# A change to a kernel

A Trainium2 kernel in raw Bass. Each change is traced through the code before it is run; then its result is given, and at the end why.

## The inputs

From the reference program:

~~~python
kernel_name = 'mk_lm_tower_d2_tok_ids512_r4_5a3b27'
~~~

The reference program's inputs, by name, type and shape:

~~~text
x: int32 [1, 2048]
L0_tok_conv_w: float32 [128, 8000, 3]
L0_attn_g: float32 [128]
L0_attn_W1: float32 [128, 128]
L0_attn_b1: float32 [128]
L0_attn_W2: float32 [128, 128]
L0_attn_b2: float32 [128]
L0_attn_dw_w: float32 [128, 128, 9]
L0_attn_dw_b: float32 [128]
L0_attn_pw_w: float32 [128, 128, 1]
L0_attn_pw_b: float32 [128]
L0_attn_Wi: float32 [128, 128]
L0_attn_bi: float32 [128]
L0_attn_Wr: float32 [128, 128]
L0_attn_br: float32 [128]
L0_attn_lam: float32 [128]
L0_attn_Wm1: float32 [128, 512]
L0_attn_bm1: float32 [512]
L0_attn_Wm2: float32 [512, 128]
L0_attn_bm2: float32 [128]
L0_ffn_Wg: float32 [128, 8]
L0_ffn_W1: float32 [8, 128, 128]
L0_ffn_b1: float32 [8, 128]
L0_ffn_W2: float32 [8, 128, 128]
L0_ffn_b2: float32 [8, 128]
L0_ffn_gamma: float32 [8, 128]
L0_ffn_beta: float32 [8, 128]
L1_attn_A: float32 [64, 64]
L1_attn_Bm: float32 [64, 128]
L1_attn_Cm: float32 [128, 64]
L1_attn_Dm: float32 [128, 128]
L1_attn_Wi: float32 [128, 128]
L1_attn_bi: float32 [128]
L1_attn_Wo: float32 [128, 128]
L1_attn_bo: float32 [128]
L1_attn_gamma: float32 [128]
L1_attn_beta: float32 [128]
L1_ffn_gate_w: float32 [16, 128]
L1_ffn_re_w1: float32 [16, 128, 512]
L1_ffn_re_b1: float32 [16, 512]
L1_ffn_re_w2: float32 [16, 512, 128]
L1_ffn_re_b2: float32 [16, 128]
L1_ffn_se_w1: float32 [2, 128, 512]
L1_ffn_se_b1: float32 [2, 512]
L1_ffn_se_w2: float32 [2, 512, 128]
L1_ffn_se_b2: float32 [2, 128]
~~~

## The kernel

This version passes the check below. Parts that the changes do not touch are left out, as marked.

~~~python
from contextlib import ExitStack
import concourse.bass as bass
from concourse import mybir
F32 = mybir.dt.float32
I32 = mybir.dt.int32
BF16 = mybir.dt.bfloat16
U32 = mybir.dt.uint32
ALU = mybir.AluOpType
ACT = mybir.ActivationFunctionType
AX = mybir.AxisListType
P = 128
T = 2048
NT = T // P
GT = 4
NG = NT // GT
GC = GT * P
TAPS0 = 3
K = 9
HALO = K // 2
MULT = 4
E0 = 8
E1 = 16
TOP1 = 4
SHARED = 2
ES = E1 + SHARED
FC = 4
NS = 64
LN_EPS = 1e-5
RMS_EPS = 1e-6
SQD = float(P) ** 0.5
SCAN_LEVELS = 7
POW_LEVELS = 4 + SCAN_LEVELS - 1
COLS = ["g", "b1", "b2", "dw_b", "pw_b", "bi", "br", "lam", "bm1_0", "bm1_1", "bm1_2", "bm1_3",
        "gamma", "beta"] + [f"moe_b1_{e}" for e in range(E0)]
ROW_BM2, ROW_BI, ROW_BO, ROW_B2, ROW_GAMMA = 0, 1, 2, 3, 3 + E0
ROWS = 3 + 2 * E0
FH = FC * P
XRING = 8
NACC = 4
RT = -(-(T * TOP1 // P + E1 - 1) // XRING) * XRING
LEAD = 3
GLEAD = 5
R_COMB = P
RW = P + E1
class BankQueue:
    def __init__(self, nc, ctx, name, banks, keys):
        self.banks = banks
        self.at = {key: n for n, key in enumerate(keys)}
        assert len(self.at) == len(keys)
        self.filled = ctx.enter_context(nc.semaphore(f"{name}_filled"))
        self.emptied = ctx.enter_context(nc.semaphore(f"{name}_emptied"))
        self.issued = 0
    def fill(self, pe, key):
        n = self.at[key]
        assert n == self.issued, (key, n, self.issued)
        self.issued += 1
        if n >= 2:
            pe.wait_ge(self.emptied, n - 1)
        return self.banks[n % 2]
    def full(self, eng, key):
        n = self.at[key]
        eng.wait_ge(self.filled, n + 1)
        return self.banks[n % 2]
    def taken(self, eng, key):
        eng.wait_ge(self.emptied, self.at[key] + 1)
def lm_tower_kernel(nc, ids, table, consts, cols, rows, attn_w, dw_w, wm1, wm2, moe_wg, moe_w1, moe_w2,
                    moe_beta, ssm_a, ssm_bT, ssm_c, ssm_d, ssm_wiT, ssm_woT, gate_wT, ffn_w1, ffn_w2, ffn_b1, ffn_b2,
                    consts_bf, slot_consts, rows_dram, sums_dram, out):
    with ExitStack() as ctx:
        def sb(name, shape, dt=F32):
            return ctx.enter_context(nc.sbuf_tensor(f"sb_{name}", shape, dt))
        def sem(name):
            return ctx.enter_context(nc.semaphore(name))
# ... lines 74 to 95 left out
        b1T = sb("b1T", [P, ES * FC])
# ... lines 97 to 101 left out
        def column(name):
            n = COLS.index(name)
            return col[:, n:n + 1]
        def spread_row(at, n=1):
            return row[:, at * P:(at + n) * P]
        tok = sb("tok", [P, NT + 2], I32)
# ... lines 108 to 151 left out
        chosen = sb("chosen", [P, NT, E1], BF16)
        rank = area_st[:, TOP1 * NT * E1:(TOP1 + 1) * NT * E1].rearrange("p (i e) -> p i e", i=NT)
        cnt = sb("cnt", [P, 6, E1])
        cnt_i = sb("cnt_i", [P, E1], I32)
# ... lines 156 to 174 left out
        pst = ctx.enter_context(nc.psum_tensor("pst", [P, 8, GC], F32))
        bank = [pst[:, b, :] for b in range(8)]
        G, I = range(NG), range(NT)
        tr = BankQueue(nc, ctx, "transposed", bank[0:2],
                       [("xT_a", g) for g in G] + [("xT_b", g) for g in G] + [("xT_c", g) for g in G]
                       + [("combT0", g) for g in G] + [("xT_d", g) for g in G] + [("uT", g) for g in G]
                       + [("xT_e", g) for g in G] + [("list",)] + [("combT1", g) for g in G])
        ma = BankQueue(nc, ctx, "for_act", bank[2:4],
                       [("l2", g) for g in G] + [(w, c) for c in G for w in ("r", "i")]
                       + [("hid0", g, e) for g in G for e in range(E0)]
                       + [("hid1", g, e, f) for g in G for e in range(SHARED) for f in range(FC)])
        mv_keys = [("woC",), ("woD",)]
        for i in range(NT):
            mv_keys += [("q", i)] + ([("pow", i)] if i < POW_LEVELS else [])
        mv_keys += [("l1", g) for g in G] + [(w, c) for c in G for w in ("z", "lx")]
        mv_keys += [("wm1", g, m) for g in G for m in range(MULT)]
        mv_keys += [("state", i) for i in I] + [("carry", k) for k in range(SCAN_LEVELS)]
        mq = BankQueue(nc, ctx, "for_dve", bank[4:6], mv_keys)
        tm_keys = [("pT", g) for g in G] + [("out0", g) for g in G] + [("logit0", g) for g in G]
        tm_keys += [("beta0", g) for g in G] + [("y0", i, half) for i in I for half in range(2)]
        tm_keys += [("hm", g) for g in G] + [("y_ssm", g) for g in G] + [("logit1", g) for g in G]
        tm_keys += [("y1", 0), ("y1", 1), ("rank",), ("y1", 2), ("y1", 3)]
        tm_keys += [("b2", g) for g in G]
        tm = BankQueue(nc, ctx, "token_major", bank[6:8], tm_keys)
        ld_const = sem("ld_const")
        ld_ids = sem("ld_ids")
        ld_ssm = sem("ld_ssm")
        ld_attn = sem("ld_attn")
        ld_moe = sem("ld_moe")
        ld_rows = sem("ld_rows")
        ld_shared = sem("ld_shared")
        ld_w1 = sem("ld_w1")
        ld_w2 = sem("ld_w2")
        gathered_in = [sem(f"gathered_in{n}") for n in range(XRING)]
# ... lines 209 to 225 left out
        dma_started = sem("dma_started")
        hid1_used = sem("hid1_used")
        total_ready = sem("total_ready")
        emb = [sem(f"emb{g}") for g in G]
# ... lines 230 to 237 left out
        ix_ready = sem("ix_ready")
        decay_ready = sem("decay_ready")
        prod_ready = sem("prod_ready")
        x1_ready = sem("x1_ready")
        ssq_ready = sem("ssq_ready")
        base_ready = sem("base_ready")
        gelu_ready = sem("gelu_ready")
        hid_ready = sem("hid_ready")
        centered = sem("centered")
        exp0_ready = sem("exp0_ready")
        gate0_dve = sem("gate0_dve")
        comb0_ready = sem("comb0_ready")
        y0_ready = sem("y0_ready")
        sq0_ready = sem("sq0_ready")
        ss0_ready = sem("ss0_ready")
        sd0_ready = sem("sd0_ready")
        v0_ready = sem("v0_ready")
        moe_ready = sem("moe_ready")
        hb_ready = sem("hb_ready")
        h2_base = sem("h2_base")
        exp1_dve = sem("exp1_dve")
        exp1_act = sem("exp1_act")
        comb1_ready = sem("comb1_ready")
        acc_ready = sem("acc_ready")
        out_done = sem("out_done")
        X_A, X_B, X_C, X_D, X_U, X_E = (NG * n for n in range(6))
        V_A, V_C, V_D, V_U, V_E = (NG * n for n in range(5))
        hid0 = work[:, 0:2 * E0 * GC].rearrange("p (s e c) -> p s e c", s=2, e=E0)
        hidm = work[:, 0:2 * MULT * GC].rearrange("p (s e c) -> p s e c", s=2, e=MULT)
        hid1 = late[:].rearrange("p s (e c) -> p s e c", e=FC)
        YR = 8
        def y_of(n):
            return early[:, 0:2, :].rearrange("p a (n c) -> p (a n) c", c=GC)[:, n % YR, :]
        def z_of(n):
            return early[:, 2:4, :].rearrange("p a (n c) -> p (a n) c", c=GC)[:, n % YR, :]
# ... lines 273 to 275 left out
        def routed_steps(eng, step, lead=LEAD):
            full = (RT - GLEAD - 1) // XRING
            for u in range(-lead, XRING):
                step(u, 0)
            with eng.Fori(1, full) as k:
                for u in range(XRING):
                    step(u, k)
            for u in range(XRING * full, RT):
                step(u, 0)
        block = ctx.enter_context(nc.Block())
        @block.sync
        def _(sp):
# ... lines 288 to 300 left out
            for dst, src in ((w_g0, moe_wg), (w_e1, moe_w1), (w_e2, moe_w2), (w_beta, moe_beta),
                             (w_g1, gate_wT), (w_b2, ffn_b2)):
                sp.dma_start(dst[:], src).then_inc(ld_moe, 16)
            for dst, src in ((b1T, ffn_b1), (tri, consts_bf[:, 0:P]), (ones, consts_bf[:, P:2 * P])):
                sp.dma_start(dst[:], src).then_inc(ld_shared, 16)
            sp.wait_ge(blank_ready, 1)
            sp.wait_ge(x_ready, NG)
            sp.dma_start(rows_dram[T:T + P, :], blank[:]).then_inc(blank_stored, 16)
            for a in range(NACC):
                sp.dma_start(sums_dram[a].rearrange("(n p) c -> p n c", p=P),
                             blank[:, 0:P].unsqueeze(1).to_broadcast([P, NT + 1, P])).then_inc(blank_stored, 16)
            sp.wait_ge(tm.filled, tm.at[("y0", NT - 1, 1)] + 1)
            sp.dma_start(w_sh1[:], ffn_w1[:, E1:ES, :]).then_inc(ld_shared, 16)
            sp.dma_start(w_sh2[:], ffn_w2[:, E1:ES, :]).then_inc(ld_shared, 16)
            sp.dma_start(w_e2_all[:], ffn_w2[:, 0:E1, :].rearrange("p e f -> p (e f)")).then_inc(ld_w2, 16)
            sp.wait_ge(moe_ready, NT)
# ... lines 317 to 330 left out
        def _(pool):
            steps = [0]
            def link(ins):
                steps[0] += 1
                ins.then_inc(pool_step, 1)
                pool.wait_ge(pool_step, steps[0])
            nc.gpsimd.memset(blank[:], 0.0).then_inc(blank_ready, 1)
            link(nc.gpsimd.memset(gathered[:, NT + 1, :], 0.0))
            pool.wait_ge(ld_ids, 16)
            for j in range(NT + 2):
                n = P - 1 if j == NT + 1 else P
                g = max(0, min((j - 2) // GT, NG - 1))
                pool.indirect_dma_start(
                    out=gathered[0:n, j, :], out_offset=None, in_=table,
                    in_offset=bass.IndirectOffsetOnAxis(ap=tok[0:n, j:j + 1], axis=0)).then_inc(emb[g], 16)
            pool.wait_ge(ld_rows, 16)
            for g in G:
                s = slice(g * GT, (g + 1) * GT)
                pool.wait_ge(x1_ready, g + 1)
                link(nc.gpsimd.tensor_tensor(h[:, s, :], h[:, s, :], skip[:, s, :], ALU.add))
                nc.gpsimd.tensor_tensor(
                    h[:, s, :], h[:, s, :],
                    spread_row(ROW_BM2).unsqueeze(1).to_broadcast([P, GT, P]), ALU.add).then_inc(base_ready, 1)
            for n in range(2 * NT):
                pool.wait_ge(y0_ready, n + 1)
                if n >= YR:
                    pool.wait_ge(moe_ready, (n - YR) // 2 + 1)
                nc.gpsimd.tensor_tensor(z_of(n), y_of(n), spread_row(ROW_GAMMA + 4 * (n % 2), 4),
                                        ALU.mult).then_inc(v0_ready, 1)
            for g in G:
                s = slice(g * GT, (g + 1) * GT)
                pool.wait_ge(x_ready, X_D + g + 1)
                nc.gpsimd.tensor_tensor(
                    h[:, s, :], h[:, s, :],
                    spread_row(ROW_BO).unsqueeze(1).to_broadcast([P, GT, P]), ALU.add).then_inc(h2_base, 1)
            pool.wait_ge(pos_ready, 1)
            for i in I:
                if i >= 4:
                    pool.wait_ge(list_done, i - 3)
                for k in range(TOP1):
                    ins = nc.gpsimd.tensor_scalar(tile_hot[:, i % 4, k, :], tile_no, stile[:, k, i:i + 1],
                                                  id1[:, i:i + 1], ALU.is_equal, ALU.mult)
                ins.then_inc(tile_hot_ready, 1)
            pool.wait_ge(rows_stored, 16)
            pool.wait_ge(blank_stored, 16 * (1 + NACC))
            def gather_rows(n, k):
                pool.wait_ge(ids_ready, n + 1 + k * XRING)
                if n >= XRING or not isinstance(k, int):
                    pool.wait_ge(ry_emptied, n + 1 - XRING + k * XRING)
                pool.sem_inc(dma_started, 1)
                pool.indirect_dma_start(
                    out=xin[:, n % XRING, :], out_offset=None, in_=rows_dram,
                    in_offset=bass.IndirectOffsetOnAxis(ap=ids_in[:, n % XRING:n % XRING + 1], axis=0)
                    ).then_inc(gathered_in[n % XRING], 16)
            def add_rows(n, k):
                a = n % NACC
                pool.wait_ge(ry_emptied, n + 1 + k * XRING)
                if n >= NACC or not isinstance(k, int):
                    pool.wait_ge(summed[a], 16 * (n // NACC + k * (XRING // NACC)))
                pool.sem_inc(dma_started, 1)
                pool.indirect_dma_start(
                    out=sums_dram[a],
                    out_offset=bass.IndirectOffsetOnAxis(ap=ids_in[:, n % XRING:n % XRING + 1], axis=0),
                    in_=yout[:, a, :], in_offset=None, compute_op=ALU.add).then_inc(summed[a], 16)
            def step(s, k):
                if s + GLEAD < RT and s + GLEAD >= 0:
                    gather_rows(s + GLEAD, k)
                if s >= 0:
                    add_rows(s, k)
            routed_steps(pool, step, GLEAD)
        @block.scalar
        def _(act):
            def root(first, g):
                s = slice(g * GT, (g + 1) * GT)
                act.wait_ge(var_ready, first + g + 1)
                if first == V_A:
                    nc.scalar.activation(nrm[:, s], mv[:, s, 1], ACT.Sqrt, scale=float(P))
                nc.scalar.activation(std[:, s], mv[:, s, 1], ACT.Sqrt, bias=eps_ln).then_inc(std_ready, 1)
            def take_xT(key, g, scale=None, bias=None):
                src = tr.full(act, (key, g))
                dst = xT[:, g * GC:(g + 1) * GC]
                if scale is None:
                    nc.scalar.copy(dst, src).then_inc(tr.emptied, 1)
                elif bias is None:
                    nc.scalar.activation(dst, src, ACT.Copy, scale=scale).then_inc(tr.emptied, 1)
                else:
                    nc.scalar.activation(dst, src, ACT.Identity, scale=scale, bias=bias).then_inc(tr.emptied, 1)
            eps_ln = LN_EPS
            act.wait_ge(ld_const, 64)
# ... lines 420 to 427 left out
            for g in G:
                src = ma.full(act, ("l2", g))
                nc.scalar.activation(gl[:, g * GC:(g + 1) * GC], src, ACT.Gelu,
                                     bias=column("b2")).then_inc(ma.emptied, 1)
            for c in G:
                for key, dst, b in (("r", rg, "br"), ("i", ig, "bi")):
                    src = ma.full(act, (key, c))
                    nc.scalar.activation(dst[:, c * GC:(c + 1) * GC], src, ACT.Sigmoid,
                                         bias=column(b)).then_inc(ma.emptied, 1)
            ma.taken(act, ("i", NG - 1))
            act.wait_ge(lam_dve, 4)
            nc.scalar.activation(ra[:], rg[:], ACT.Exp, scale=lamv[:, 8:9]).then_inc(decay_ready, 1)
            nc.scalar.activation(rb[:], rg[:], ACT.Exp, scale=lamv[:, 9:10]).then_inc(decay_ready, 1)
            act.wait_ge(decay_ready, 2)
            nc.scalar.activation(rb[:], rb[:], ACT.Sqrt, scale=-1.0, bias=1.0).then_inc(decay_ready, 1)
            for g in G:
                act.wait_ge(x1_ready, g + 1)
# ... lines 445 to 453 left out
            for g in G:
                for m in range(MULT):
                    n = g * MULT + m
                    src = mq.full(act, ("wm1", g, m))
                    if n >= 2:
                        act.wait_ge(hid_ready, n - 1)
                    nc.scalar.activation(zc[:, n % 2, :], src, ACT.Gelu,
                                         bias=column(f"bm1_{m}")).then_inc(gelu_ready, 1)
            for g in G:
                root(V_C, g)
# ... lines 464 to 467 left out
            for g in G:
                src = tr.full(act, ("combT0", g))
                nc.scalar.copy(combT[0:E0, g * GC:(g + 1) * GC], src[0:E0, :]).then_inc(tr.emptied, 1)
            def hidden0(g):
                if g >= 2:
                    act.wait_ge(tm.filled, tm.at[("y0", (g - 1) * GT - 1, 1)] + 1)
                for e in range(E0):
                    src = ma.full(act, ("hid0", g, e))
                    nc.scalar.activation(hid0[:, g % 2, e, :], src, ACT.Relu,
                                         bias=column(f"moe_b1_{e}")).then_inc(ma.emptied, 1)
            def squares(i):
                for half in range(2):
                    act.wait_ge(y0_ready, 2 * i + half + 1)
                    y = y_of(2 * i + half)
                    for q in range(4):
                        e = 4 * half + q
                        ins = nc.scalar.activation(sq[:, half, q * P:(q + 1) * P], y[:, q * P:(q + 1) * P],
                                                   ACT.Square, accum_out=ss[:, i, e:e + 1])
                ins.then_inc(sq0_ready, 1)
                act.wait_ge(sq0_ready, i + 1)
                nc.scalar.activation(ss[:, i, :], ss[:, i, :], ACT.Sqrt, scale=1.0 / P,
                                     bias=eps_ln).then_inc(sd0_ready, 1)
            hidden0(0)
            for g in G:
                if g + 1 < NG:
                    hidden0(g + 1)
                for i in range(g * GT, (g + 1) * GT):
                    squares(i)
            for g in G:
                root(V_D, g)
            for g in G:
                take_xT("xT_d", g)
            for g in G:
                root(V_U, g)
            for g in G:
                take_xT("uT", g, scale=column("gamma"), bias=column("beta"))
            for g in G:
                root(V_E, g)
            for g in G:
                take_xT("xT_e", g)
            act.wait_ge(exp1_dve, 1)
            nc.scalar.activation(lg1[:], lg1[:], ACT.Exp).then_inc(exp1_act, 1)
            act.wait_ge(exp1_dve, 2)
            nc.scalar.activation(top[:, :, 0:TOP1], top[:, :, 0:TOP1], ACT.Exp).then_inc(exp1_act, 1)
            act.wait_ge(ld_shared, 80)
            for g in G:
                for e in range(SHARED):
                    n = g * SHARED + e
                    if g and e < SHARED - 1:
                        act.wait_ge(hid1_used, g)
                    elif g:
                        act.wait_ge(tm.filled, tm.at[("y1", g - 1)] + 1)
                    for f in range(FC):
                        b = (E1 + e) * FC + f
                        src = ma.full(act, ("hid1", g, e, f))
                        nc.scalar.activation(hid1[:, n % 2, f, :], src, ACT.Gelu,
                                             bias=b1T[:, b:b + 1]).then_inc(ma.emptied, 1)
            src = tr.full(act, ("list",))
            nc.scalar.copy(list_f[:], src[:, 0:RT]).then_inc(tr.emptied, 1)
            for g in G:
                src = tr.full(act, ("combT1", g))
                nc.scalar.copy(combT[:, g * GC:(g + 1) * GC], src[0:ES, :]).then_inc(tr.emptied, 1)
            act.wait_ge(slot_ready, 1)
            def step(s, k):
                n = s + 1
                if n < 0 or n >= RT:
                    return
                at = k * XRING + n
                act.wait_ge(rt_filled, at + 1)
                e = act.value_load(expert_of[0:1, bass.ds(at, 1)], min_val=0, max_val=E1 - 1)
                for f in range(FC):
                    ins = nc.scalar.activation(hT[:, n % 2, f, :], bank[4 + n % 2][:, f * P:(f + 1) * P],
                                               ACT.Gelu, bias=b1T[:, bass.ds(e * FC + f, 1)])
                ins.then_inc(rt_emptied, 1)
            routed_steps(act, step)
        @block.vector
        def _(dve):
            steps = [0]
            def mark(ins):
                steps[0] += 1
                ins.then_inc(dve_step, 1)
            def settle():
                dve.wait_ge(dve_step, steps[0])
            def link(ins):
                mark(ins)
                settle()
            def stats(src, g):
                for i in range(g * GT, (g + 1) * GT):
                    ins = nc.vector.bn_stats(bn[:, i, :], src[:, i, :])
                link(ins)
                for i in range(g * GT, (g + 1) * GT):
                    ins = nc.vector.bn_aggr(mv[:, i, :], bn[:, i, :])
                ins.then_inc(var_ready, 1)
            def normalise(src, dst, first, g, scale=None, signal=True):
                s = slice(g * GT, (g + 1) * GT)
                if scale is None:
                    dve.wait_ge(std_ready, first + g + 1)
                    link(nc.vector.reciprocal(rstd[:, s], std[:, s]))
                    scale = rstd
                for i in range(g * GT, (g + 1) * GT):
                    ins = nc.vector.tensor_scalar(dst[:, i, :], src[:, i, :], mv[:, i, 0:1],
                                                  scale[:, i:i + 1], ALU.subtract, ALU.mult)
                if signal:
                    ins.then_inc(x_ready, 1)
                else:
                    mark(ins)
            def copy_out(queue, key, dst, rows=P, width=GC):
                src = queue.full(dve, key)
                nc.vector.tensor_copy(dst, src[0:rows, 0:width]).then_inc(queue.emptied, 1)
            dve.wait_ge(ld_const, 64)
            mark(nc.vector.memset(lpad[:, 0:HALO], 0.0))
            mark(nc.vector.memset(lpad[:, HALO + T:], 0.0))
            mark(nc.vector.memset(carry[:, 0:1], 0.0))
            link(nc.vector.memset(comb[:, :, E1:ES], 1.0 / SHARED))
            dve.wait_ge(ld_const, 64)
            lam = column("lam")
# ... lines 584 to 670 left out
            for g in G:
                for m in range(MULT):
# ... lines 673 to 675 left out
                    if m == 0 and g >= 2:
                        dve.wait_ge(tm.filled, tm.at[("out0", g - 2)] + 1)
                    mark(nc.vector.scalar_tensor_tensor(
                        out=hidm[:, g % 2, m, :], in0=src, scalar=column(f"bm1_{m}"), in1=zc[:, n % 2, :],
# ... lines 680 to 683 left out
            for g in G:
                s = slice(g * GT, (g + 1) * GT)
                dve.wait_ge(base_ready, g + 1)
                src = tm.full(dve, ("out0", g)).rearrange("p (i f) -> p i f", i=GT)
                nc.vector.tensor_tensor(h[:, s, :], src, h[:, s, :], ALU.add).then_inc(tm.emptied, 1)
            dve.wait_ge(ld_moe, 96)
# ... lines 690 to 698 left out
            for g in G:
                tm.taken(dve, ("out0", g))
                stats(h, g)
            for g in G:
                normalise(h, xn, V_C, g)
            for g in G:
                src = tm.full(dve, ("logit0", g))[:, 0:GT * E0].rearrange("p (i e) -> p i e", i=GT)
                nc.vector.tensor_copy(lg0[:, g * GT:(g + 1) * GT, :], src).then_inc(tm.emptied, 1)
            tm.taken(dve, ("logit0", NG - 1))
            for i in I:
                mark(nc.vector.max(top[:, i, :], lg0[:, i, :]))
# ... lines 710 to 719 left out
            def one_hot(dst, tmp, k, weight, n, keep=None):
                out_ = dst if k == 0 else tmp
                io = iota[:, 0:n].unsqueeze(1).to_broadcast([P, NT, n])
                hit = out_ if keep is None else keep
                link(nc.vector.tensor_tensor(hit, io, topf[:, :, k:k + 1].to_broadcast([P, NT, n]), ALU.is_equal))
                link(nc.vector.tensor_tensor(out_, hit, weight.to_broadcast([P, NT, n]), ALU.mult))
                if k:
                    link(nc.vector.tensor_tensor(dst, dst, tmp, ALU.add))
            comb0 = comb[:, :, 0:E0]
            for k in range(2):
                one_hot(comb0, hot[:, :, 0:E0], k, sm[:, 2 + k, :].unsqueeze(2), E0)
            dve.sem_inc(comb0_ready, 1)
            for g in G:
                s = slice(g * GT, (g + 1) * GT)
                src = tm.full(dve, ("beta0", g)).rearrange("p (i f) -> p i f", i=GT)
                nc.vector.tensor_tensor(h[:, s, :], src, h[:, s, :], ALU.add).then_inc(tm.emptied, 1)
            tm.taken(dve, ("beta0", NG - 1))
            def take_y(n):
                if n >= YR:
                    dve.wait_ge(sd0_ready, (n - YR) // 2 + 1)
                    dve.wait_ge(v0_ready, n - YR + 1)
                src = tm.full(dve, ("y0", n // 2, n % 2))
                nc.vector.tensor_tensor(y_of(n), src, spread_row(ROW_B2 + 4 * (n % 2), 4),
                                        ALU.add).then_inc(tm.emptied, 1)
                tm.taken(dve, ("y0", n // 2, n % 2))
                dve.sem_inc(y0_ready, 1)
            def add_tiles(i):
                dve.wait_ge(sd0_ready, i + 2)
                dve.wait_ge(v0_ready, 2 * (i + 2))
                link(nc.vector.reciprocal(sc[:, i:i + 2, :], ss[:, i:i + 2, :]))
                link(nc.vector.tensor_tensor(sc[:, i:i + 2, :], sc[:, i:i + 2, :], comb[:, i:i + 2, 0:E0], ALU.mult))
                for e in range(E0):
                    for t in (i, i + 1):
                        z = z_of(2 * t + e // 4)[:, (e % 4) * P:(e % 4 + 1) * P]
                        if e:
                            dve.wait_ge(dve_step, steps[0] - 1)
                        mark(nc.vector.scalar_tensor_tensor(out=h[:, t, :], in0=z, scalar=sc[:, t, e:e + 1],
                                                            in1=h[:, t, :], op0=ALU.mult, op1=ALU.add))
                settle()
                dve.sem_inc(moe_ready, 2)
            for i in range(0, NT + 2, 2):
                if i < NT:
                    for n in range(2 * i, 2 * i + 4):
                        take_y(n)
                if i >= 2:
                    add_tiles(i - 2)
                    if i % GT == 0:
                        stats(h, i // GT - 1)
            for g in G:
                normalise(h, xn, V_D, g)
            for g in G:
                s = slice(g * GT, (g + 1) * GT)
                src = tm.full(dve, ("hm", g)).rearrange("p (i f) -> p i f", i=GT)
                nc.vector.tensor_tensor(skip[:, s, :], src,
                                        spread_row(ROW_BI).unsqueeze(1).to_broadcast([P, GT, P]),
                                        ALU.add).then_inc(tm.emptied, 1)
                tm.taken(dve, ("hm", g))
                stats(skip, g)
            for g in G:
                normalise(skip, xn, V_U, g)
# ... lines 780 to 783 left out
            settle()
            dve.sem_inc(gate0_dve, 1)
            for k in range(SCAN_LEVELS):
                w = P - 2 ** k
                src = mq.full(dve, ("carry", k))
                nc.vector.tensor_tensor(carry[:, 1 + 2 ** k:P + 1], carry[:, 1 + 2 ** k:P + 1],
                                        src[0:NS, 0:w], ALU.add).then_inc(mq.emptied, 1)
                mq.taken(dve, ("carry", k))
            for g in G:
                s = slice(g * GT, (g + 1) * GT)
                dve.wait_ge(h2_base, g + 1)
                src = tm.full(dve, ("y_ssm", g)).rearrange("p (i f) -> p i f", i=GT)
                nc.vector.tensor_tensor(h[:, s, :], src, h[:, s, :], ALU.add).then_inc(tm.emptied, 1)
                tm.taken(dve, ("y_ssm", g))
                stats(h, g)
            def take_shared(g):
                s = slice(g * GT, (g + 1) * GT)
                src = tm.full(dve, ("y1", g)).rearrange("p (i f) -> p i f", i=GT)
                nc.vector.scalar_tensor_tensor(out=h[:, s, :], in0=src, scalar=1.0 / SHARED, in1=h[:, s, :],
                                               op0=ALU.mult, op1=ALU.add).then_inc(tm.emptied, 1)
            for g in G:
                normalise(h, xn, V_E, g)
            for g in G:
                src = tm.full(dve, ("logit1", g))[:, 0:GT * E1].rearrange("p (i e) -> p i e", i=GT)
                nc.vector.tensor_copy(lg1[:, g * GT:(g + 1) * GT, :], src).then_inc(tm.emptied, 1)
            tm.taken(dve, ("logit1", NG - 1))
            link(nc.vector.tensor_reduce(sm[:, 0, :], lg1[:], AX.X, ALU.max))
            nc.vector.tensor_tensor(lg1[:], lg1[:], sm[:, 0, :].unsqueeze(2).to_broadcast([P, NT, E1]),
# ... lines 812 to 825 left out
            nc.vector.tensor_tensor(top[:, :, 0:TOP1], top[:, :, 0:TOP1],
                                    sm[:, 2, :].unsqueeze(2).to_broadcast([P, NT, TOP1]),
                                    ALU.subtract).then_inc(exp1_dve, 1)
            dve.wait_ge(exp1_act, 2)
            link(nc.vector.tensor_reduce(sm[:, 3, :], top[:, :, 0:TOP1], AX.X, ALU.add))
            link(nc.vector.reciprocal(sm[:, 3, :], sm[:, 3, :]))
            link(nc.vector.tensor_tensor(top[:, :, 0:TOP1], top[:, :, 0:TOP1],
                                         sm[:, 3, :].unsqueeze(2).to_broadcast([P, NT, TOP1]), ALU.mult))
            comb1 = comb[:, :, 0:E1]
            for k in range(TOP1):
                one_hot(comb1, hot[:], k, top[:, :, k:k + 1], E1, choice[:, k])
            dve.sem_inc(comb1_ready, 1)
            take_shared(0)
            link(nc.vector.tensor_tensor(hot[:], choice[:, 0], choice[:, 1], ALU.add))
            link(nc.vector.tensor_tensor(hot[:], hot[:], choice[:, 2], ALU.add))
            nc.vector.tensor_tensor(chosen[:], hot[:], choice[:, 3], ALU.add).then_inc(chosen_ready, 1)
            nc.vector.tensor_copy(x_row[:, :, R_COMB:], comb[:, :, 0:E1]).then_inc(rows_ready, 1)
            mark(nc.vector.memset(cnt[:, 5, :], 1.0))
            take_shared(1)
            src = tm.full(dve, ("rank",))
            mark(nc.vector.tensor_copy(rank[:], src[:, 0:NT * E1].rearrange("p (i e) -> p i e", i=NT)))
            nc.vector.tensor_scalar(cnt[:, 0, :], src[:, NT * E1:NT * E1 + E1], float(P - 1), None,
                                    ALU.add).then_inc(tm.emptied, 1)
            tm.taken(dve, ("rank",))
            link(nc.vector.tensor_copy(cnt_i[:], cnt[:, 0, :]))
            link(nc.vector.tensor_scalar(cnt_i[:], cnt_i[:], P.bit_length() - 1, None, ALU.arith_shift_right))
            link(nc.vector.tensor_copy(cnt[:, 1, :], cnt_i[:]))
            link(nc.vector.tensor_tensor_scan(cnt[:, 2, :], cnt[:, 5, :], cnt[:, 1, :], 0.0, ALU.mult, ALU.add))
            link(nc.vector.tensor_tensor(cnt[:, 3, :], cnt[:, 2, :], cnt[:, 1, :], ALU.subtract))
            link(nc.vector.tensor_scalar(cnt[:, 4, :], cnt[:, 3, :], float(P), None, ALU.mult))
            link(nc.vector.tensor_tensor(rank[:], rank[:], cnt[:, 4, :].unsqueeze(1).to_broadcast([P, NT, E1]),
                                         ALU.add))
            for k in range(TOP1):
                mark(nc.vector.tensor_tensor(choice[:, k], choice[:, k], rank[:], ALU.mult))
            settle()
            link(nc.vector.tensor_reduce(slot_f[:], choice[:], AX.X, ALU.add))
            link(nc.vector.tensor_copy(slot[:], slot_f[:]))
            link(nc.vector.tensor_scalar(slot_bits[:], slot[:], P.bit_length() - 1, None, ALU.arith_shift_right))
            mark(nc.vector.tensor_copy(stile[:], slot_bits[:]))
            settle()
            nc.vector.scalar_tensor_tensor(out=spos[:], in0=stile[:], scalar=-float(P), in1=slot_f[:],
                                           op0=ALU.mult, op1=ALU.add).then_inc(pos_ready, 1)
            dve.wait_ge(pos_ready, 1)
            for i in I:
                if i >= 4:
                    dve.wait_ge(list_done, i - 3)
                for k in range(TOP1):
                    ins = nc.vector.tensor_scalar(pos_hot[:, i % 4, k, :], pos_no, spos[:, k, i:i + 1], None,
                                                  ALU.is_equal)
                ins.then_inc(pos_hot_ready, 1)
                if i == NT // 2:
                    take_shared(2)
            link(nc.vector.tensor_tensor(past[:], tile_no[0:1, :].unsqueeze(2).to_broadcast([1, RT, E1]),
                                         cnt[0:1, 2, :].unsqueeze(1).to_broadcast([1, RT, E1]), ALU.is_ge))
            link(nc.vector.tensor_reduce(expert_f[:], past[:], AX.X, ALU.add))
            link(nc.vector.tensor_scalar(expert_of[:], expert_f[:], float(E1 - 1), None, ALU.min))
            tr.taken(dve, ("list",))
            link(nc.vector.tensor_scalar(unused[:], list_f[:], 0.0, spare1, ALU.is_equal, ALU.mult))
            link(nc.vector.scalar_tensor_tensor(out=list_f[:], in0=list_f[:], scalar=-1.0, in1=unused[:],
                                                op0=ALU.add, op1=ALU.add))
            nc.vector.tensor_copy(slot_list[:], list_f[:]).then_inc(slot_ready, 1)
            take_shared(3)
            for g in G:
                s = slice(g * GT, (g + 1) * GT)
                src = tm.full(dve, ("b2", g)).rearrange("p (i f) -> p i f", i=GT)
                nc.vector.tensor_tensor(h[:, s, :], src, h[:, s, :], ALU.add).then_inc(tm.emptied, 1)
            tm.taken(dve, ("b2", NG - 1))
            dve.wait_ge(slot_ready, 1)
            def step(s, k):
# ... lines 895 to 928 left out
        def _(pe):
            def mm(out_, lhsT, rhs, start=True, stop=True):
                return nc.tensor.matmul(out_, lhsT, rhs, start=start, stop=stop)
            def transpose_group(key, g, first):
                pe.wait_ge(x_ready, first + g + 1)
                dst = tr.fill(pe, (key, g))
                for j in range(GT):
                    ins = nc.tensor.transpose(dst[:, j * P:(j + 1) * P], xn[:, g * GT + j, :], ident[:])
                ins.then_inc(tr.filled, 1)
            pe.wait_ge(ld_ssm, 96)
            A, AT = w_a[:, 0:NS], w_a[:, NS:2 * NS]
# ... lines 940 to 943 left out
            for i in I:
# ... lines 945 to 947 left out
                if i < POW_LEVELS:
                    if i:
                        mq.taken(pe, ("pow", i - 1))
                    N, NT_ = (A, AT) if i == 0 else (powers[:, i, 0:NS], powers[:, i, NS:2 * NS])
# ... lines 952 to 958 left out
            for g in G:
                tr.taken(pe, ("xT_a", g))
                x = xT[:, g * GC:(g + 1) * GC]
                mm(mq.fill(pe, ("l1", g)), w_attn[:, 0, :], x).then_inc(mq.filled, 1)
                mm(ma.fill(pe, ("l2", g)), w_attn[:, 1, :], x).then_inc(ma.filled, 1)
            mq.taken(pe, ("l1", NG - 1))
            for c in G:
# ... lines 966 to 972 left out
                x = lx[:, c * GC:(c + 1) * GC]
                mm(ma.fill(pe, ("r", c)), w_attn[:, 4, :], x).then_inc(ma.filled, 1)
                mm(ma.fill(pe, ("i", c)), w_attn[:, 3, :], x).then_inc(ma.filled, 1)
            for g in G:
                pe.wait_ge(prod_ready, g + 1)
# ... lines 978 to 1008 left out
            def combine_transposed(key, n, ready):
                pe.wait_ge(ready, 1)
                for g in G:
                    dst = tr.fill(pe, (key, g))
                    for j in range(GT):
                        ins = nc.tensor.transpose(dst[0:n, j * P:(j + 1) * P], comb[:, g * GT + j, 0:n], ident[:])
                    ins.then_inc(tr.filled, 1)
            def weighted_rows(key, ckey, n, w):
                for g in G:
                    tr.taken(pe, (ckey, g))
                    dst = tm.fill(pe, (key, g))
                    for j in range(GT):
                        i = g * GT + j
                        ins = mm(dst[:, j * P:(j + 1) * P], combT[0:n, i * P:(i + 1) * P], w[:])
                    ins.then_inc(tm.filled, 1)
            def hidden0(g):
                for e in range(E0):
                    mm(ma.fill(pe, ("hid0", g, e)), w_e1[:, e, :],
                       xT[:, g * GC:(g + 1) * GC]).then_inc(ma.filled, 1)
            combine_transposed("combT0", E0, comb0_ready)
            weighted_rows("beta0", "combT0", E0, w_beta)
# ... lines 1030 to 1081 left out
            for g in G:
# ... lines 1083 to 1087 left out
                ins.then_inc(tm.filled, 1)
            def hidden1(g, e):
                for f in range(FC):
                    mm(ma.fill(pe, ("hid1", g, e, f)), w_sh1[:, e, f * P:(f + 1) * P],
                       xT[:, g * GC:(g + 1) * GC]).then_inc(ma.filled, 1)
            def ranks():
                pe.wait_ge(chosen_ready, 1)
                dst = tm.fill(pe, ("rank",))
                mm(dst[:, 0:NT * E1], tri[:], chosen[:].rearrange("p i e -> p (i e)"), True, False)
                for d in range(1, NT):
                    mm(dst[:, d * E1:NT * E1], ones[:], chosen[:, 0:NT - d, :].rearrange("p i e -> p (i e)"),
                       False, d == NT - 1)
                for i in I:
                    ins = mm(dst[:, NT * E1:(NT + 1) * E1], ones[:], chosen[:, i, :], i == 0, i == NT - 1)
                ins.then_inc(tm.filled, 1)
            def list_tiles(lo, hi):
                for i in range(lo, hi):
                    dst = tr.fill(pe, ("list",)) if i == 0 else tr.banks[tr.at[("list",)] % 2]
                    pe.wait_ge(pos_hot_ready, i + 1)
                    pe.wait_ge(tile_hot_ready, i + 1)
                    for k in range(TOP1):
                        ins = mm(dst[:, 0:RT], pos_hot[:, i % 4, k, :], tile_hot[:, i % 4, k, :],
                                 i == 0 and k == 0, i == NT - 1 and k == TOP1 - 1)
                    ins.then_inc(tr.filled if i == NT - 1 else list_done, 1)
            pe.wait_ge(ld_shared, 80)
            hidden1(0, 0)
            for g in G:
                dst = tm.fill(pe, ("y1", g))
                for e in range(SHARED):
                    n = g * SHARED + e
                    if n + 1 < SHARED * NG:
                        hidden1((n + 1) // SHARED, (n + 1) % SHARED)
                    ma.taken(pe, ("hid1", g, e, FC - 1))
                    for j in range(GT):
                        for f in range(FC):
                            ins = nc.tensor.matmul(
                                dst[:, j * P:(j + 1) * P], hid1[:, n % 2, f, j * P:(j + 1) * P],
                                w_sh2[:, e, f * P:(f + 1) * P], start=(e == 0 and j == 0 and f == 0),
                                stop=(e == SHARED - 1 and j == GT - 1 and f == FC - 1), skip_group_check=True)
                    if e < SHARED - 1:
                        ins.then_inc(hid1_used, 1)
                        if g == NG - 1:
                            list_tiles(6, NT)
                ins.then_inc(tm.filled, 1)
                if g == 1:
                    ranks()
                if g == 2:
                    list_tiles(0, 6)
            combine_transposed("combT1", ES, comb1_ready)
            weighted_rows("b2", "combT1", ES, w_b2)
            for q in (tr, ma, mq, tm):
                pe.wait_ge(q.emptied, len(q.at))
            pe.wait_ge(ld_w1, 16)
            pe.wait_ge(ld_w2, 16)
            pe.wait_ge(slot_ready, 1)
            loaded = {}
            def expert(n, k):
                if (n, id(k)) not in loaded:
                    loaded[n, id(k)] = pe.value_load(expert_of[0:1, bass.ds(n + k * XRING, 1)],
                                                     min_val=0, max_val=E1 - 1)
                return loaded[n, id(k)]
            def free(emptied, n, k):
                if n >= 2 or not isinstance(k, int):
                    pe.wait_ge(emptied, n - 1 + k * XRING)
            def step(s, k):
# ... lines 1153 to 1165 left out
                if 0 <= n < RT:
                    pe.wait_ge(rh_emptied, n + 1 + k * XRING)
                    free(rt_emptied, n, k)
                    for f in range(FC):
                        ins = nc.tensor.transpose(bank[4 + n % 2][:, f * P:(f + 1) * P],
                                                  hpre[:, n % 2, f * P:(f + 1) * P], ident[:])
                    ins.then_inc(rt_filled, 1)
                n = s
                if n >= 0:
                    e = expert(n, k)
                    pe.wait_ge(rt_emptied, n + 1 + k * XRING)
                    free(ry_emptied, n, k)
                    for f in range(FC):
                        ins = mm(bank[6 + n % 2][:, 0:P], hT[:, n % 2, f, :],
                                 w_e2_all[:, bass.ds(e * FH + f * P, P)], f == 0, f == FC - 1)
                    ins.then_inc(ry_filled, 1)
            routed_steps(pe, step)
def kernel(**inputs):
# ... lines 1184 to 1199 left out
    numbers = np.concatenate([np.arange(T).reshape(P, NT) + 1, T + 1 + np.arange(P)[:, None],
                              np.tile(np.arange(P), (P, 1)), np.tile(np.arange(RT), (P, 1))], axis=1)
# ... lines 1202 to 1235 left out
    args = [nc.dram_tensor(f"in_{k}", a.shape, mybir.dt.from_np(a.dtype), kind="ExternalInput").ap()
            for k, a in arrays.items()]
    args.append(nc.dram_tensor("rows", (T + P, RW), F32, kind="Internal").ap())
    args.append([nc.dram_tensor(f"sums{a}", (T + P, P), F32, kind="Internal").ap() for a in range(NACC)])
    args.append(nc.dram_tensor("out", (1, T, P), F32, kind="ExternalOutput").ap())
# ... lines 1241 to 1244 left out
~~~

## The check

Each version is built for the chip and then run in the instruction-level simulator with its race detector on. The run must end, and the outputs must be finite and agree with the reference within bounds. A version can fail by a data race, a semaphore race, a deadlock, NaN or inf, wrong values, a read of memory that it has not written, or a refusal by the build. The simulator fills memory that was never written with NaN and refuses most reads of bytes that still belong to an earlier tile.

## Change 1, to the kernel above

~~~diff
--- before.py
+++ after.py
@@ -193,7 +193,7 @@
         tm_keys = [("pT", g) for g in G] + [("out0", g) for g in G] + [("logit0", g) for g in G]
         tm_keys += [("beta0", g) for g in G] + [("y0", i, half) for i in I for half in range(2)]
         tm_keys += [("hm", g) for g in G] + [("y_ssm", g) for g in G] + [("logit1", g) for g in G]
-        tm_keys += [("y1", 0), ("y1", 1), ("rank",), ("y1", 2), ("y1", 3)]
+        tm_keys += [("y1", 0), ("rank",), ("y1", 1), ("y1", 2), ("y1", 3)]
         tm_keys += [("b2", g) for g in G]
         tm = BankQueue(nc, ctx, "token_major", bank[6:8], tm_keys)
         ld_const = sem("ld_const")
@@ -247,9 +247,7 @@
         exp0_ready = sem("exp0_ready")
         gate0_dve = sem("gate0_dve")
         comb0_ready = sem("comb0_ready")
-        y0_ready = sem("y0_ready")
         sq0_ready = sem("sq0_ready")
-        ss0_ready = sem("ss0_ready")
         sd0_ready = sem("sd0_ready")
         v0_ready = sem("v0_ready")
         moe_ready = sem("moe_ready")
@@ -352,7 +350,7 @@
                     h[:, s, :], h[:, s, :],
                     spread_row(ROW_BM2).unsqueeze(1).to_broadcast([P, GT, P]), ALU.add).then_inc(base_ready, 1)
             for n in range(2 * NT):
-                pool.wait_ge(y0_ready, n + 1)
+                tm.taken(pool, ("y0", n // 2, n % 2))
                 if n >= YR:
                     pool.wait_ge(moe_ready, (n - YR) // 2 + 1)
                 nc.gpsimd.tensor_tensor(z_of(n), y_of(n), spread_row(ROW_GAMMA + 4 * (n % 2), 4),
@@ -477,7 +475,7 @@
                                          bias=column(f"moe_b1_{e}")).then_inc(ma.emptied, 1)
             def squares(i):
                 for half in range(2):
-                    act.wait_ge(y0_ready, 2 * i + half + 1)
+                    tm.taken(act, ("y0", i, half))
                     y = y_of(2 * i + half)
                     for q in range(4):
                         e = 4 * half + q
@@ -505,23 +503,27 @@
                 root(V_E, g)
             for g in G:
                 take_xT("xT_e", g)
+            def hidden1(g, e):
+                n = g * SHARED + e
+                if g and e < SHARED - 1:
+                    act.wait_ge(hid1_used, g)
+                elif g:
+                    act.wait_ge(tm.filled, tm.at[("y1", g - 1)] + 1)
+                for f in range(FC):
+                    b = (E1 + e) * FC + f
+                    src = ma.full(act, ("hid1", g, e, f))
+                    nc.scalar.activation(hid1[:, n % 2, f, :], src, ACT.Gelu,
+                                         bias=b1T[:, b:b + 1]).then_inc(ma.emptied, 1)
+            act.wait_ge(ld_shared, 80)
             act.wait_ge(exp1_dve, 1)
             nc.scalar.activation(lg1[:], lg1[:], ACT.Exp).then_inc(exp1_act, 1)
+            hidden1(0, 0)
             act.wait_ge(exp1_dve, 2)
             nc.scalar.activation(top[:, :, 0:TOP1], top[:, :, 0:TOP1], ACT.Exp).then_inc(exp1_act, 1)
-            act.wait_ge(ld_shared, 80)
-            for g in G:
+            hidden1(0, 1)
+            for g in range(1, NG):
                 for e in range(SHARED):
-                    n = g * SHARED + e
-                    if g and e < SHARED - 1:
-                        act.wait_ge(hid1_used, g)
-                    elif g:
-                        act.wait_ge(tm.filled, tm.at[("y1", g - 1)] + 1)
-                    for f in range(FC):
-                        b = (E1 + e) * FC + f
-                        src = ma.full(act, ("hid1", g, e, f))
-                        nc.scalar.activation(hid1[:, n % 2, f, :], src, ACT.Gelu,
-                                             bias=b1T[:, b:b + 1]).then_inc(ma.emptied, 1)
+                    hidden1(g, e)
             src = tr.full(act, ("list",))
             nc.scalar.copy(list_f[:], src[:, 0:RT]).then_inc(tr.emptied, 1)
             for g in G:
@@ -741,8 +743,6 @@
                 src = tm.full(dve, ("y0", n // 2, n % 2))
                 nc.vector.tensor_tensor(y_of(n), src, spread_row(ROW_B2 + 4 * (n % 2), 4),
                                         ALU.add).then_inc(tm.emptied, 1)
-                tm.taken(dve, ("y0", n // 2, n % 2))
-                dve.sem_inc(y0_ready, 1)
             def add_tiles(i):
                 dve.wait_ge(sd0_ready, i + 2)
                 dve.wait_ge(v0_ready, 2 * (i + 2))
@@ -755,16 +755,16 @@
                             dve.wait_ge(dve_step, steps[0] - 1)
                         mark(nc.vector.scalar_tensor_tensor(out=h[:, t, :], in0=z, scalar=sc[:, t, e:e + 1],
                                                             in1=h[:, t, :], op0=ALU.mult, op1=ALU.add))
+                    if e % 2 == 1 and i + 2 < NT:
+                        take_y(2 * (i + 2) + e // 2)
                 settle()
                 dve.sem_inc(moe_ready, 2)
-            for i in range(0, NT + 2, 2):
-                if i < NT:
-                    for n in range(2 * i, 2 * i + 4):
-                        take_y(n)
-                if i >= 2:
-                    add_tiles(i - 2)
-                    if i % GT == 0:
-                        stats(h, i // GT - 1)
+            for n in range(4):
+                take_y(n)
+            for i in range(0, NT, 2):
+                add_tiles(i)
+                if (i + 2) % GT == 0:
+                    stats(h, i // GT)
             for g in G:
                 normalise(h, xn, V_D, g)
             for g in G:
@@ -835,13 +835,12 @@
             for k in range(TOP1):
                 one_hot(comb1, hot[:], k, top[:, :, k:k + 1], E1, choice[:, k])
             dve.sem_inc(comb1_ready, 1)
-            take_shared(0)
             link(nc.vector.tensor_tensor(hot[:], choice[:, 0], choice[:, 1], ALU.add))
             link(nc.vector.tensor_tensor(hot[:], hot[:], choice[:, 2], ALU.add))
             nc.vector.tensor_tensor(chosen[:], hot[:], choice[:, 3], ALU.add).then_inc(chosen_ready, 1)
             nc.vector.tensor_copy(x_row[:, :, R_COMB:], comb[:, :, 0:E1]).then_inc(rows_ready, 1)
             mark(nc.vector.memset(cnt[:, 5, :], 1.0))
-            take_shared(1)
+            take_shared(0)
             src = tm.full(dve, ("rank",))
             mark(nc.vector.tensor_copy(rank[:], src[:, 0:NT * E1].rearrange("p (i e) -> p i e", i=NT)))
             nc.vector.tensor_scalar(cnt[:, 0, :], src[:, NT * E1:NT * E1 + E1], float(P - 1), None,
@@ -873,8 +872,8 @@
                     ins = nc.vector.tensor_scalar(pos_hot[:, i % 4, k, :], pos_no, spos[:, k, i:i + 1], None,
                                                   ALU.is_equal)
                 ins.then_inc(pos_hot_ready, 1)
-                if i == NT // 2:
-                    take_shared(2)
+                if i in (3, 11):
+                    take_shared(1 + i // 8)
             link(nc.vector.tensor_tensor(past[:], tile_no[0:1, :].unsqueeze(2).to_broadcast([1, RT, E1]),
                                          cnt[0:1, 2, :].unsqueeze(1).to_broadcast([1, RT, E1]), ALU.is_ge))
             link(nc.vector.tensor_reduce(expert_f[:], past[:], AX.X, ALU.add))
@@ -1126,12 +1125,12 @@
                                 stop=(e == SHARED - 1 and j == GT - 1 and f == FC - 1), skip_group_check=True)
                     if e < SHARED - 1:
                         ins.then_inc(hid1_used, 1)
-                        if g == NG - 1:
+                        if g == 2:
                             list_tiles(6, NT)
                 ins.then_inc(tm.filled, 1)
+                if g == 0:
+                    ranks()
                 if g == 1:
-                    ranks()
-                if g == 2:
                     list_tiles(0, 6)
             combine_transposed("combT1", ES, comb1_ready)
             weighted_rows("b2", "combT1", ES, w_b2)
~~~

### Trace

1. The diff, hunk by hunk.
 - `tm_keys`: rank moves from third to second of the last `tm` block (PSUM banks 6 and 7).
 - Semaphores `y0_ready` and `ss0_ready` are dropped.
 - Pool, z loop: the wait becomes `tm.taken(pool, ("y0", ...))` on `tm.emptied`.
 - ACT `squares`: the same replacement.
 - ACT: `hidden1(g, e)` becomes a function; its (0,0) and (0,1) calls sit around the second Exp, and the `ld_shared` wait moves up.
 - DVE `take_y`: the settling wait and the `y0_ready` increment are removed.
 - DVE `add_tiles`: `take_y` for the next two tiles is interleaved, and the outer loop is rewritten.
 - DVE: `take_shared(0)` moves to where `take_shared(1)` was; `take_shared(1)` and `take_shared(2)` go to i=3 and i=11 of the `pos_hot` loop.
 - PE: `ranks()` after g=0, `list_tiles(0, 6)` after g=1, `list_tiles(6, NT)` inside g=2.

2. Indices of `tm`. pT, out0, logit0, beta0 take 16 keys, y0 takes 32, hm, y_ssm, logit1 take 12: 60 in all. So y1_0=60, rank=61, y1_1=62, y1_2=63, y1_3=64, b2=65..68. PE's new fill order is y1_0, `ranks()` after g=0, y1_1, y1_2, y1_3, b2, so `assert n == self.issued` holds.

3. Removed `y0_ready`. Do Pool and ACT still see finished bytes? `take_y` carries `.then_inc(tm.emptied, 1)` on the very instruction that writes `y_of(n)`. The Trainium skill (PSUM page) says an increment attached to an engine instruction fires on its completion. Pool waits for emptied >= at+1, and only DVE increments that semaphore, on a strict FIFO queue. y0 n=0 is index 16, so the wait is for 17; n=31 is 47, a wait for 48. Both readers are ordered after the write.

4. Ring of `y_of`, YR=8. Which take overwrites a slot still read? `add_tiles(i)` takes n = 2(i+2)+e//2 for e=1,3,5,7: 4..7 at i=0, 16..19 at i=6, 28..31 at i=12, none at i=14. With the first four, all 32 are taken once. For n=16: `sd0_ready` >= 5 and `v0_ready` >= 9, so squares of tile 4 and z of n=8 have finished reading. The slot is free.

5. Does interleaving block? `add_tiles(0)` waits for sd0 >= 2 and v0 >= 4, which needs y0 n=0..3, taken beforehand. `add_tiles(4)` waits for sd0 >= 6: ACT first runs `hidden0(2)`, which waits for y0 tile 3 (n=7) filled, and n=7 was taken in `add_tiles(0)`. `hidden0(3)` needs n=15, taken in `add_tiles(4)`, before squares(8) is needed in `add_tiles(8)`. Pool's z n=8 needs `moe_ready` >= 1, given at the end of `add_tiles(0)`. No cycle appears here.

6. The chain on `h`: `dve.wait_ge(dve_step, steps[0] - 1)` counts only marked instructions, and `take_y` marks nothing. At e=1, t=i the wait covers the e=0 update of the same tile, as before. `stats` runs at i=2, 6, 10, 14 for g=0..3, after `settle()`.

7. ACT `hidden1`. Slot n%2: (1,0) has n=2 and waits for `hid1_used` >= 1, set after the n=0 reads; (1,1) has n=3 and waits for tm.filled >= 61, set after the n=1 reads; (2,1) waits for 63 and (3,1) for 64. Each follows from the new numbering. PE's matching `hidden1` calls are issued ahead in the same order. The early (0,0) call needs only `xT`, `w_sh1` and `b1T`, and `act.wait_ge(ld_shared, 80)` now precedes it. Lines 812 to 825, between the two `exp1_dve` signals, are left out.

8. The start of the shared and routed overlap. PE fills 60, sets filled 61, then `ranks()` waits for `chosen_ready`, which DVE sets without any y1 tile. Fill 61 needs emptied >= 60, met by logit1. Fill 62 needs emptied >= 61, met by `take_shared(0)`, which waits for filled 61. DVE then takes rank (filled 62, emptied 62). y1_1 completes and sets filled 63.

9. PE then runs `list_tiles(0, 6)`, waiting for `pos_hot_ready` 1 to 6. DVE emits i=0..3, then `take_shared(1 + 3 // 8)` = `take_shared(1)`, which needs filled 63: already there. i=4 waits for list_done 1, i=5 for 2, both produced by PE. DVE reaches i=9, which needs list_done 6, the total of the first part.

10. PE goes on to g=2: fill 63 waits for emptied >= 62, met. In e=0 it runs `hidden1(2, 1)`, the multiplies and `hid1_used`, then enters `list_tiles(6, NT)`. This call stands inside `if e < SHARED - 1`, before e=1 and before `ins.then_inc(tm.filled, 1)` of g=2.

11. What does DVE wait for meanwhile? i=10 needs list_done 7 and i=11 needs 8, both given by tiles 6 and 7. After i=11, `if i in (3, 11): take_shared(1 + i // 8)` calls `take_shared(2)`. Its `tm.full(dve, ("y1", 2))` waits for tm.filled >= 64. Filled stands at 63, and the 64th increment is the g=2 one of step 10.

12. PE meanwhile consumes tiles 8 to 11 and at tile 12 executes `pe.wait_ge(pos_hot_ready, 13)`. Increment 13 comes from DVE's i=12, which follows `take_shared(2)` in DVE's stream. PE waits for DVE's i=12, DVE waits for PE's y1_2, and y1_2 lies after `list_tiles(6, NT)` in PE's stream. Only PE increments tm.filled and only DVE increments `pos_hot_ready`, so nothing else can release either. In the passing order the second list part sat in g=3, when y1_2 was already filled, so `take_shared(2)` could finish.

13. Others follow them into the stall: Pool stops at tile_hot i=15, which needs list_done 12 (tile 11 gives the twelfth, so it may finish), ACT waits for the list bank or hid1 space, and the output is never written.

14. Weighing: the y0 rewiring and the new ring order close on printed waits. The cycle between `take_shared(2)` at i=11 and `list_tiles(6, NT)` inside g=2 holds on every schedule, because both are program order on one queue each. No earlier race was found on the printed lines. The forecast is that the run stops with PE at `pos_hot_ready` 13 and DVE at tm.filled 64.

Verdict before the run: it deadlocks (chance of passing: 3 in 100).

### Result

The version deadlocked.

~~~text
DeadlockException: Deadlock detected!
simulate(): machine quiescent with 21 timeline(s) still parked — deadlock:
  core 0 I-1209: parked on SemWait { wait: SyncWait { sync_type: semaphore, id: 102, ant_name: Some("for_act_filled"), wait_mode: sem_ge_imm, wait_value: Some(69), wait_reg: None }, receive_overhead_ns: 8 }
  core 0 I-357: parked on SemWait { wait: SyncWait { sync_type: semaphore, id: 133, ant_name: Some("ids_ready"), wait_mode: sem_ge_imm, wait_value: Some(1), wait_reg: None }, receive_overhead_ns: 8 }
  core 0 I-3692: parked on SemWait { wait: SyncWait { sync_type: semaphore, id: 106, ant_name: Some("token_major_filled"), wait_mode: sem_ge_imm, wait_value: Some(64), wait_reg: None }, receive_overhead_ns: 7 }
[cut]
~~~

## Trying a fix

Step 12 found it: `token_major_filled` 64 is DVE's `take_shared(2)`. `for_act_filled` 69 is ACT's hidden tile (3,0), behind PE's list part; `ids_ready` 1 is Pool's first gather. The list is cut. PE must fill y1_2 before tile 12 and keep the last tiles in g=3.

~~~diff
--- before.py
+++ after.py
@@ -1127,5 +1127,7 @@
                         ins.then_inc(hid1_used, 1)
                         if g == 2:
-                            list_tiles(6, NT)
+                            list_tiles(6, 12)
+                        if g == NG - 1:
+                            list_tiles(12, NT)
                 ins.then_inc(tm.filled, 1)
                 if g == 0:
~~~

Tiles 6 to 11 need `pos_hot_ready` 12, which DVE gives at i=11 before `take_shared(2)`. PE then fills y1_2, DVE empties it, and i=12 needs only list_done 9. Filling y1_3 needs emptied 63, given by `take_shared(1)`. The list again ends in g=3, as in the passing kernel, so its readers start no sooner relative to g=3. A race from buffers shared in left-out lines is the remaining risk. Chance of passing: 88 in 100.

The patched version passed the check.

The run confirms the split: the deadlock is gone and no second fault shows. The patched version was not run on a chip. It cures the cycle and gives up part of the change, since tiles 12 to 15 go back to g=3. "PE must fill y1_2 before tile 12 and keep the last tiles in g=3" is too strong: by the printed waits DVE could instead call `take_shared(2)` after i=15, with the whole second list part left in g=2.

## Why change 1 failed

The deciding rule: each engine meets its waits in program order, so an increment that stands behind a wait that is never met never comes.

Before the change, `take_shared(2)` also stood inside the `pos_hot` loop, at i=8, but the second list part ran at g=3, after PE had filled y1_2. A chip would likely hang too: the Trainium skill's hang page names unsatisfiable semaphore waits as a cause.

The trace in hindsight. The forecast was right. Steps 10 to 12 decided it. The printed part of the message does not show PE's own wait, but it fixes PE's place: Pool is past i=15, so tile 11 is done; ACT lacks (3,0), so PE has not left the list part; and DVE, stopped in `take_shared(2)`, has given only 12 of `pos_hot_ready`.

Step 13 is wrong on two engines. "Pool stops at tile_hot i=15" does not hold: tiles 0 to 11 give the twelve increments it needs, as the step's own bracket allows, and the message has Pool further on, at its first `gather_rows`. "ACT waits for the list bank or hid1 space" does not hold either: ACT lacks its input for `("hid1", 3, 0, 0)`, and `hid1_used` is already 3.

The patched version leaves the y0 rewiring and the moved rank key of the failing version untouched, so the simulator finds no fault in those.

To carry over. When a consumer's tile take or a producer's block of work is moved, list for each side what it must issue before the increment that the other awaits, and check that no wait in that list needs a step that the other issues only after its own wait.
